# A change to a kernel

A Trainium2 kernel in Tile for eight cores. Each change is traced through the code before it is run; then its result is given, and at the end why.

## The inputs

From the reference program:

~~~python
kernel_name = 'mk_adaln_d1_jaxref_r8_c58ec4'
~~~

The reference program's inputs, by name, type and shape, before any split over the cores:

~~~text
L0_attn_x: bfloat16 [8, 512, 128]
L0_attn_wq: bfloat16 [1024, 128]
L0_attn_wk: bfloat16 [1024, 128]
L0_attn_wv: bfloat16 [1024, 128]
L0_attn_wo: bfloat16 [128, 1024]
L0_ffn_g_shared: bfloat16 [128]
L0_ffn_W1_s: bfloat16 [2, 128, 512]
L0_ffn_b1_s: bfloat16 [2, 512]
L0_ffn_W2_s: bfloat16 [2, 512, 128]
L0_ffn_b2_s: bfloat16 [2, 128]
L0_ffn_g_routed: bfloat16 [128]
L0_ffn_W1_r: bfloat16 [8, 128, 512]
L0_ffn_b1_r: bfloat16 [8, 512]
L0_ffn_W2_r: bfloat16 [8, 512, 128]
L0_ffn_b2_r: bfloat16 [8, 128]
L0_ffn_centroids: bfloat16 [128, 8]
L0_c: bfloat16 [8, 128]
L0_wmod: bfloat16 [128, 768]
~~~

## The kernel

This version passes the check below.

~~~python
from contextlib import ExitStack
from concourse import mybir, bass
import concourse.tile as tile
from concourse.masks import make_identity
AF = mybir.ActivationFunctionType
ALU = mybir.AluOpType
BF = mybir.dt.bfloat16
F32 = mybir.dt.float32
ET = mybir.EngineType
SHIFT = -40.0
PSUM = bass.MemoryType.PSUM
def input_shard_spec():
    b = ("core_a", "core_b", "hbm")
    return {"L0_attn_x": (b, None, None), "L0_c": (b, None)}
def bc(ap, shape):
    return ap.broadcast_to(shape)
def kernel(tc, ins, outs):
    nc = tc.nc
    out = outs[0]
    V, A, G, T = nc.vector, nc.scalar, nc.gpsimd, nc.tensor
    with ExitStack() as es:
        cp = es.enter_context(tc.tile_pool(name="const", bufs=1))
        wp = es.enter_context(tc.tile_pool(name="work", bufs=2))
        es.enter_context(tc.manual_schedule(engines={ET.PE, ET.Activation, ET.DVE, ET.Pool}))
        xin = ins["L0_attn_x"]
        X0 = cp.tile([128, 128], BF, name="X0")
        X1 = cp.tile([128, 3, 128], BF, name="X1")
        col = cp.tile([128, 3], BF, name="col")
        W3 = [cp.tile([128, 8, 128], BF, name=f"W{i}") for i in range(3)]
        wmA = cp.tile([128, 256], BF, name="wmA")
        wmB = cp.tile([128, 512], BF, name="wmB")
        wo = cp.tile([128, 1024], BF, name="wo")
        b1t = cp.tile([10, 512], BF, name="b1t")
        b2 = cp.tile([10, 128], BF, name="b2")
        cen = cp.tile([128, 8], BF, name="cen")
        W1 = cp.tile([128, 10, 512], BF, name="W1")
        W2 = cp.tile([128, 10, 4, 128], BF, name="W2")
        def xg(g):
            return X0[:] if g == 0 else X1[:, g - 1, :]
        def qkv(i, k):
            return dict(out=W3[i][:], in_=ins[k].rearrange("(b p) c -> p b c" if i == 2 else "(p b) c -> p b c", b=8))
        nc.sync.dma_start(out=X0[:], in_=xin[0].rearrange("(h q p) c -> q h p c", h=2, q=4)[0])
        nc.scalar.dma_start(out=col[:, 0:1], in_=ins["L0_c"].rearrange("a c -> c a"))
        G.dma_start(out=wmA[:], in_=ins["L0_wmod"][:, 0:256])
        nc.sync.dma_start(**qkv(0, "L0_attn_wq"))
        nc.sync.dma_start(**qkv(1, "L0_attn_wk"))
        nc.sync.dma_start(**qkv(2, "L0_attn_wv"))
        for hf in range(2):
            nc.sync.dma_start(out=X1[64 * hf:64 * hf + 64], in_=xin[0, 256 * hf + 64:256 * hf + 256, :].rearrange("(g p) c -> p g c", p=64))
        nc.sync.dma_start(out=wmB[:], in_=ins["L0_wmod"][:, 256:768])
        nc.sync.dma_start(out=wo[:], in_=ins["L0_attn_wo"][:, :])
        nc.sync.dma_start(out=col[:, 1:2], in_=ins["L0_ffn_g_shared"][:].rearrange("(c a) -> c a", a=1))
        nc.sync.dma_start(out=col[:, 2:3], in_=ins["L0_ffn_g_routed"][:].rearrange("(c a) -> c a", a=1))
        nc.sync.dma_start(out=cen[:], in_=ins["L0_ffn_centroids"][:, :])
        nc.sync.dma_start(out=b1t[0:2, :], in_=ins["L0_ffn_b1_s"][:, :])
        nc.sync.dma_start(out=b1t[2:10, :], in_=ins["L0_ffn_b1_r"][:, :])
        nc.sync.dma_start(out=W1[:, 0:2], in_=ins["L0_ffn_W1_s"].rearrange("e c h -> c e h"))
        nc.sync.dma_start(out=W1[:, 2:10], in_=ins["L0_ffn_W1_r"].rearrange("e c h -> c e h"))
        nc.sync.dma_start(out=W2[:, 0:2], in_=ins["L0_ffn_W2_s"].rearrange("e (p k) c -> p e k c", k=4))
        nc.sync.dma_start(out=W2[:, 2:10], in_=ins["L0_ffn_W2_r"].rearrange("e (p k) c -> p e k c", k=4))
        nc.sync.dma_start(out=b2[0:8, :], in_=ins["L0_ffn_b2_r"][:, :])
        nc.sync.dma_start(out=b2[8:10, :], in_=ins["L0_ffn_b2_s"][:, :])
        A.preload_act_table_set("natural_log_exp_and_others")
        warm = cp.tile([128, 512], BF, name="warm")
        V.memset(warm[:], 0.0)
        idf = cp.tile([128, 128], F32, name="idf")
        make_identity(nc, idf[:])
        idb = cp.tile([128, 128], BF, name="idb")
        G.tensor_copy(idb[:], idf[:])
        mhalf = cp.tile([128, 3, 1], F32, name="mhalf")
        G.memset(mhalf[:], -0.5)
        ebase = cp.tile([128, 8], F32, name="ebase")
        G.memset(ebase[:], 2.718281828459045)
        hT, QT, KT, VA, OT = [], [], [], [], []
        for g in range(4):
            hT.append(cp.tile([128, 128], BF, name=f"hT{g}"))
            QT.append(cp.tile([128, 2, 16, 32], BF, name=f"QT{g}"))
            KT.append(cp.tile([128, 2, 16, 32], BF, name=f"KT{g}"))
            VA.append(cp.tile([128, 2, 2, 4, 65], BF, name=f"VA{g}"))
            OT.append(cp.tile([128, 8, 128], BF, name=f"OT{g}"))
            G.memset(VA[g][:, :, :, :, 64:65], 1.0)
        WT = [cp.tile([128, 1024], BF, name=f"WT{i}") for i in range(3)]
        WoT = cp.tile([128, 8, 128], BF, name="WoT")
        mrow = cp.tile([128, 4, 128], F32, name="mrow")
        gbb = cp.tile([128, 128], BF, name="gbb")
        saca = cp.tile([128, 2], F32, name="saca")
        b1T = cp.tile([128, 4, 10], F32, name="b1T")
        cenf = cp.tile([128, 8], F32, name="cenf")
        Rall = cp.tile([128, 8, 2, 4, 1], F32, name="Rall")
        xT = cp.tile([128, 512], BF, name="xT")
        lg = cp.tile([128, 4, 8], F32, name="lg")
        pw = cp.tile([128, 4, 8], F32, name="pw")
        nl = cp.tile([128, 4, 8], F32, name="nl")
        bounce = nc.dram_tensor("bounce", [512, 128], F32)
        base4 = cp.tile([128, 4, 128], F32, name="base4")
        psI = tc.tile_pool(name="psI", bufs=1, space=PSUM)
        pi_ = psI.__enter__()
        bk = [pi_.tile([128, 512], F32, name=f"bk{i}") for i in range(8)]
        def mt(shape, dt, name):
            return pm_.tile(shape, dt, tag="m", name=name)
        def small(name, n=1):
            return wp.tile([128, n], F32, tag=name, name=name)
        def rstd_pool(var, eps, tag):
            e, r = small(tag + "e"), small(tag + "r")
            G.tensor_scalar(e[:], var, eps, None, op0=ALU.add)
            G.tensor_tensor(r[:], e[:], mhalf[:, 0], op=ALU.pow)
            return r
        def rstd_act(var, eps, tag):
            e, r = small(tag + "e"), small(tag + "r")
            A.activation(e[:], var, AF.Ln, bias=eps)
            A.activation(r[:], e[:], AF.Exp, scale=-0.5)
            return r
        def stats(x, mv):
            st = small("bs6", 6)
            V.bn_stats(st[:], x)
            V.bn_aggr(mv, st[:])
        def ln1_t(g, xn):
            pt = mt([128, 128], BF, "pt")
            T.transpose(pt[:], xn[:], idb[:])
            return pt
        def ln1_b(g, pt):
            V.tensor_scalar(hT[g][:], pt[:], saca[:, 1:2], saca[:, 0:1], op0=ALU.mult, op1=ALU.add)
        def wtr(i, pa, pb):
            for b in range(8):
                T.transpose((pa if b < 5 else pb)[:, 128 * (b % 5):128 * (b % 5) + 128], W3[i][:, b, :], idb[:])
        def wev(i, pa, pb):
            for cp_, p, lo, n in ((V.tensor_copy, pa, 0, 5), (A.copy, pb, 5, 3)):
                cp_(WT[i][:].rearrange("h (c b q) -> h b c q", b=8, c=16)[:, lo:lo + n], p[:, 0:128 * n].rearrange("h (b c q) -> h b c q", b=n, c=16))
        def qkm(g, i, half, pq):
            for c in range(8):
                pos = 4 * (c % 2) + c // 2
                for hf in range(2):
                    T.matmul(pq[64 * hf:64 * hf + 64, 64 * pos:64 * pos + 64], lhsT=WT[i][:, 64 * (8 * half + c):64 * (8 * half + c) + 64],
                             rhs=hT[g][:, 64 * hf:64 * hf + 64], start=True, stop=True)
        def qkc(g, i, half, pq, copy, pp=slice(0, 2), lo=0, hi=8):
            copy((QT, KT)[i][g][:, pp, 8 * half + lo:8 * half + hi, :], pq[:].rearrange("p (c q t) -> p q c t", c=8, q=2)[:, pp, lo:hi, :])
        def qk(g, i, half, copy):
            pq = mt([128, 512], F32, "pq")
            qkm(g, i, half, pq)
            qkc(g, i, half, pq, copy)
        def vproj(g, hf, copy):
            wv = WT[2][:].rearrange("p (i j r) -> p i j r", i=2, j=4)
            pv = mt([128, 512], F32, "pv")
            for pp in range(2):
                for j in range(4):
                    T.matmul(pv[32 * j:32 * j + 32, 256 * pp:256 * pp + 256], lhsT=hT[g][:, 64 * hf + 32 * pp:64 * hf + 32 * pp + 32],
                             rhs=wv[:, :, j, :], start=True, stop=True, tile_position=(0, 32 * j))
            copy(VA[g][:, hf, :, :, 0:64], pv[:].rearrange("p (a b d) -> p a b d", a=2, b=4))
        VS = {}
        def vfull(g, hf, copy):
            if hf == 0:
                VS[g] = wp.tile([128, 16, 65], BF, tag="VS", name="VS")
                G.memset(VS[g][:, :, 64:65], 1.0)
            if hf < 2:
                pv = mt([128, 512], F32, "pv")
                T.matmul(pv[:], lhsT=hT[g][:], rhs=WT[2][:, 512 * hf:512 * hf + 512], start=True, stop=True)
                copy(VS[g][:].rearrange("p (j k) d -> p j k d", j=4)[:, :, 2 * hf:2 * hf + 2, 0:64], pv[:].rearrange("p (j r d) -> p j r d", j=4, r=2))
            if hf == 2:
                vb = nc.dram_tensor(f"vb{g}", [128, 1040], BF)
                nc.sync.dma_start(out=vb[:, :], in_=VS[g][:].rearrange("p c d -> p (c d)"))
                for h in range(4):
                    nc.sync.dma_start(out=VA[g][:, h // 2, h % 2, :, :].rearrange("p k d -> p (k d)"),
                                      in_=vb[32 * h:32 * h + 32, :].rearrange("t (j x) -> j t x", j=4))
        St, Pt, Ot = {}, {}, {}
        def S_(n):
            q, jb = n // 4, n % 4
            g, pp = q // 2, q % 2
            S = St[n] = ps_.tile([128, 2, 512], F32, tag="s", name="S")
            for hd in range(2):
                T.matmul(S[:, hd, :], lhsT=KT[g][64 * hd:64 * hd + 64, pp, 4 * jb:4 * jb + 4, :],
                         rhs=QT[g][64 * hd:64 * hd + 64, pp, :, :], start=True, stop=True)
        def E_(n):
            P = Pt[n] = wp.tile([128, 2, 512], BF, tag="P", name="P", bufs=6)
            A.activation(P[:], St.pop(n)[:], AF.Exp, scale=0.125, bias=SHIFT)
        def AV_(n):
            q, jb = n // 4, n % 4
            g, pp = q // 2, q % 2
            if jb == 0:
                Ot[q] = po_.tile([128, 2, 512], F32, tag="o", name="O")
            P = Pt.pop(n)
            O = Ot[q][:, :, 0:260].rearrange("p h (b d) -> p h b d", b=4)
            if n > 23 and jb < 3:
                T.matmul(Ot[q][:, 0, 260:512], lhsT=idb[:], rhs=warm[:, 0:252], start=(jb == 0), stop=False, skip_group_check=True)
            for hd in range(2):
                for ib in range(4):
                    T.matmul(O[:, hd, ib, :], lhsT=P[:, hd, 128 * ib:128 * ib + 128], rhs=VA[g][:, hd, pp, jb, :],
                             start=(jb == 0 and ib == 0 and not (n > 23 and hd == 0)), stop=(jb == 3 and ib == 3), skip_group_check=True)
            if jb == 3:
                norm(q)
        Ons = {}
        def norm(q):
            O = Ot.pop(q)[:, :, 0:260].rearrange("p h (b d) -> p h b d", b=4)
            V.reciprocal(Rall[:, q], O[:, :, :, 64:65])
            On = Ons[q] = wp.tile([128, 2, 4, 64], BF, tag="On", name="On", bufs=4)
            V.tensor_mul(On[:], O[:, :, :, 0:64], bc(Rall[:, q], [128, 2, 4, 64]))
        def otr(q):
            g, pp = q // 2, q % 2
            pT = mt([128, 2, 2, 128], BF, "pT")
            for hd in range(2):
                for i2 in range(2):
                    T.transpose(pT[:, hd, i2, :], Ons[q][:, hd, 2 * i2:2 * i2 + 2, :], idb[:])
            dst = OT[g][:].rearrange("p k (h q t) -> p h k q t", h=2, q=2)[:, :, :, pp, :]
            V.tensor_copy(dst, pT[:].rearrange("p h i (c t) -> p h (i c) t", c=4))
        st = [dict() for _ in range(4)]
        def post1(g):
            py = st[g]["py"] = mt([128, 128], F32, "py")
            T.matmul(py[:], lhsT=idb[:], rhs=xg(g), start=True, stop=False)
            for k in range(8):
                T.matmul(py[:], lhsT=OT[g][:, k, :], rhs=WoT[:, k, :], start=False, stop=(k == 7))
        def post2(g):
            py = st[g]["py"]
            mv = small("mv", 2)
            stats(py[:], mv[:])
            x1 = st[g]["x1"] = wp.tile([128, 128], F32, tag="x1", name="x1")
            V.tensor_copy(x1[:], py[:])
            r = rstd_pool(mv[:, 1:2], 1e-5, "b")
            u = st[g]["u"] = wp.tile([128, 128], F32, tag="u", name="u")
            G.tensor_scalar(u[:], x1[:], mv[:, 0:1], r[:], op0=ALU.subtract, op1=ALU.mult)
            G.tensor_mul(u[:], u[:], mrow[:, 2, :])
            G.tensor_add(u[:], u[:], mrow[:, 1, :])
        def msq(u):
            junk = wp.tile([128, 128], F32, tag="junk", name="junk")
            ms = small("ms")
            V.tensor_tensor_reduce(junk[:], u[:], u[:], 1.0 / 128, 0.0, op0=ALU.mult, op1=ALU.add, accum_out=ms[:])
            return ms
        def post3(g):
            u = st[g]["u"]
            r2 = rstd_pool(msq(u)[:], 1.1920929e-07, "c")
            ur = st[g]["ur"] = wp.tile([128, 128], BF, tag="ur", name="ur")
            G.tensor_scalar(ur[:], u[:], r2[:], None, op0=ALU.mult)
        def post4(g):
            pt = mt([128, 128], BF, "ptu")
            T.transpose(pt[:], st[g]["ur"][:], idb[:])
            V.tensor_copy(xT[:].rearrange("c (h q t) -> c h q t", h=2, q=4)[:, :, g, :], pt[:].rearrange("c (h t) -> c h t", h=2))
        def post5(g):
            u, x1 = st[g]["u"], st[g]["x1"]
            pu = mt([128, 128], F32, "pu")
            T.transpose(pu[:], u[:], idf[:])
            uT = st[g]["uT"] = wp.tile([128, 128], F32, tag="uT", name="uT")
            V.tensor_copy(uT[:], pu[:])
            bs = wp.tile([128, 128], F32, tag="bs", name="bs")
            G.tensor_mul(bs[:], u[:], mrow[:, 3, :])
            G.tensor_add(bs[:], bs[:], x1[:])
            for hf in range(2):
                nc.sync.dma_start(out=bounce[256 * hf + 64 * g:256 * hf + 64 * g + 64, :], in_=bs[64 * hf:64 * hf + 64, :])
        def post6(g):
            pl = mt([128, 8], F32, "pl")
            T.matmul(pl[:], lhsT=st[g]["uT"][:], rhs=cenf[:], start=True, stop=True)
            V.tensor_copy(lg[:, g, :], pl[:])
            V.tensor_scalar(nl[:, g, :], lg[:, g, :], -1.0, 87.0, op0=ALU.mult, op1=ALU.min)
            if g == 2:
                A.activation(pw[:, 0:3, :], nl[:, 0:3, :], AF.Exp)
            elif g == 3:
                G.tensor_tensor(pw[:, g, :], ebase[:], nl[:, g, :], op=ALU.pow)
        def chain1(g):
            py = st[g]["py"]
            mv = small("mv", 2)
            stats(py[:], mv[:])
            r = rstd_pool(mv[:, 1:2], 1e-5, "b")
            tt = wp.tile([128, 128], F32, tag="tt", name="tt")
            V.scalar_tensor_tensor(tt[:], in0=py[:], scalar=mv[:, 0:1], in1=mrow[:, 2, :], op0=ALU.subtract, op1=ALU.mult)
            x1 = st[g]["x1"] = wp.tile([128, 128], F32, tag="x1", name="x1")
            V.tensor_copy(x1[:], py[:])
            st[g]["tt"], st[g]["r"] = tt, r
        def chain2(g):
            u = st[g]["u"] = wp.tile([128, 128], F32, tag="u", name="u")
            V.scalar_tensor_tensor(u[:], in0=st[g]["tt"][:], scalar=st[g]["r"][:], in1=mrow[:, 1, :], op0=ALU.mult, op1=ALU.add)
            st[g]["r2"] = rstd_pool(msq(u)[:], 1.1920929e-07, "c")
        def chain3(g):
            ur = st[g]["ur"] = wp.tile([128, 128], BF, tag="ur", name="ur")
            V.tensor_scalar(ur[:], st[g]["u"][:], st[g]["r2"][:], None, op0=ALU.mult)
        def warmup(k, n=512):
            for _ in range(k):
                T.matmul(bk[7][:, 0:n], lhsT=warm[:, 0:128], rhs=warm[:, 0:n], start=True, stop=True)
        warmup(7)
        mv0 = cp.tile([128, 2], F32, name="mv0")
        stats(X0[:], mv0[:])
        r0 = rstd_act(mv0[:, 1:2], 1e-5, "a")
        cf = small("cf")
        sl = small("sl")
        shl = cp.tile([128, 2], BF, name="shl")
        V.tensor_scalar(cf[:], col[:, 0:1], -87.0, None, op0=ALU.max)
        A.activation(sl[:], cf[:], AF.Exp, scale=-1.0)
        xn0 = wp.tile([128, 128], BF, tag="xn0", name="xn0")
        V.tensor_scalar(xn0[:], X0[:], mv0[:, 0:1], r0[:], op0=ALU.subtract, op1=ALU.mult)
        V.tensor_scalar(sl[:], sl[:], 1.0, None, op0=ALU.add)
        V.reciprocal(sl[:], sl[:])
        V.tensor_scalar(cf[:], col[:, 0:1], 1.0, None, op0=ALU.mult)
        V.tensor_scalar(shl[:, 0:1], sl[:], cf[:], None, op0=ALU.mult)
        V.scalar_tensor_tensor(shl[:, 1:2], in0=sl[:], scalar=cf[:], in1=shl[:, 0:1], op0=ALU.mult, op1=ALU.subtract)
        pt0 = bk[0][:].bitcast(BF)
        T.transpose(pt0[:, 0:128], xn0[:], idb[:])
        pm = bk[1]
        pwb = [bk[i][:].bitcast(BF) for i in range(2, 6)]
        wtr(0, pwb[0], pwb[1])
        warmup(2)
        for k in range(2):
            for q in range(2):
                T.matmul(pm[:, k:k + 1], lhsT=wmA[:, 128 * k:128 * k + 128], rhs=shl[:, q:q + 1], start=(q == 0), stop=(q == 1))
        wev(0, pwb[0], pwb[1])
        V.tensor_copy(saca[:, 0:1], pm[:, 0:1])
        V.tensor_scalar(saca[:, 1:2], pm[:, 1:2], 1.0, None, op0=ALU.add)
        V.tensor_scalar(hT[0][:], pt0[:, 0:128], saca[:, 1:2], saca[:, 0:1], op0=ALU.mult, op1=ALU.add)
        wtr(1, pwb[2], pwb[3])
        qkm(0, 0, 0, bk[6])
        qkm(0, 0, 1, bk[7])
        wev(1, pwb[2], pwb[3])
        qkc(0, 0, 0, bk[6], V.tensor_copy, slice(0, 1))
        qkc(0, 0, 1, bk[7], A.copy, slice(0, 1))
        qkm(0, 1, 0, bk[0])
        qkm(0, 1, 1, bk[1])
        qkc(0, 1, 0, bk[0], V.tensor_copy, slice(0, 1))
        qkc(0, 0, 1, bk[7], A.copy, slice(1, 2))
        qkc(0, 0, 0, bk[6], A.copy, slice(1, 2))
        qkc(0, 1, 1, bk[1], V.tensor_copy, slice(0, 1))
        qkc(0, 1, 0, bk[0], V.tensor_copy, slice(1, 2))
        qkc(0, 1, 1, bk[1], V.tensor_copy, slice(1, 2))
        psI.__exit__(None, None, None)
        pm_ = es.enter_context(tc.tile_pool(name="psM", bufs=2, space=PSUM, reuse_waits="tile"))
        psO = tc.tile_pool(name="psO", bufs=1, space=PSUM, reuse_waits="tile", side="right")
        po_ = psO.__enter__()
        psS = tc.tile_pool(name="psS", bufs=2, space=PSUM, reuse_waits="tile")
        ps_ = psS.__enter__()
        def wvt():
            p2 = mt([128, 1024], BF, "pw2")
            for b in range(8):
                T.transpose(p2[:, 128 * b:128 * b + 128], W3[2][:, b, :], idb[:])
            V.tensor_copy(WT[2][:], p2[:])
        S_(0)
        E_(0)
        S_(1)
        bg = {n: [] for n in range(33)}
        mvs = cp.tile([128, 3, 2], F32, name="mvs")
        r13 = cp.tile([128, 3, 1], F32, name="r13")
        xns = [cp.tile([128, 128], BF, name=f"xn{g}") for g in range(1, 4)]
        def ln1_next(gs, E):
            for g in gs:
                stats(X1[:, g, :], mvs[:, g, :])
            r = r13[:, gs[0]:gs[-1] + 1]
            G.tensor_scalar(r, mvs[:, gs[0]:gs[-1] + 1, 1:2], 1e-5, None, op0=ALU.add)
            G.tensor_tensor(r, r, mhalf[:, 0:len(gs)], op=ALU.pow)
            return lambda: [E.tensor_scalar(xns[g][:], X1[:, g, :], mvs[:, g, 0:1], r13[:, g], op0=ALU.subtract, op1=ALU.mult) for g in gs]
        def late_const():
            prow = mt([128, 512], F32, "prow")
            for q in range(2):
                T.matmul(prow[:], lhsT=bc(shl[:, q:q + 1], [128, 128]), rhs=wmB[:], start=(q == 0), stop=(q == 1))
            return prow
        def late_sign():
            for k in (0, 3):
                m = mrow[:, k, :]
                ge = wp.tile([128, 128], F32, tag="ge", name="ge")
                lt = wp.tile([128, 128], F32, tag="lt", name="lt")
                hi = wp.tile([128, 128], F32, tag="hi", name="hi")
                lo = wp.tile([128, 128], F32, tag="lo", name="lo")
                G.tensor_scalar(ge[:], m, 0.0, None, op0=ALU.is_ge)
                G.tensor_scalar(lt[:], m, 0.0, None, op0=ALU.is_lt)
                G.tensor_scalar(hi[:], m, 0.25, None, op0=ALU.max)
                G.tensor_scalar(lo[:], m, -0.25, None, op0=ALU.min)
                G.tensor_mul(ge[:], ge[:], hi[:])
                G.tensor_mul(lt[:], lt[:], lo[:])
                G.tensor_add(m, ge[:], lt[:])
            G.tensor_scalar(mrow[:, 2, :], mrow[:, 2, :], 1.0, None, op0=ALU.add)
            G.tensor_copy(gbb[:], mrow[:, 3, :])
        def late_b1():
            p = mt([128, 4, 10], BF, "pb1")
            for k in range(4):
                T.transpose(p[:, k, :], b1t[:].rearrange("e (p k) -> e k p", k=4)[:, k, :], idb[0:10, 0:10])
            V.tensor_copy(b1T[:], p[:])
            G.tensor_copy(cenf[:], cen[:])
        def w1s(e0, e1):
            V.tensor_scalar(W1[:, e0:e1], W1[:, e0:e1], col[:, 1 + (e0 >= 2):2 + (e0 >= 2)], None, op0=ALU.mult)
        def w2s(e):
            V.tensor_mul(W2[:, e], W2[:, e], bc(gbb[:].rearrange("p (a c) -> p a c", a=1), [128, 4, 128]))
        def b2s():
            G.tensor_mul(b2[:], b2[:], gbb[0:10, :])
        def add(n, f, *a):
            bg[n].append(lambda: f(*a))
        def hTn(g):
            ln1_b(g, ln1_t(g, xns[g - 1]))
        def ga_wo(h):
            p = mt([128, 512], BF, "pwo")
            for k in range(4):
                T.transpose(p[:, 128 * k:128 * k + 128], wo[:, 512 * h + 128 * k:512 * h + 128 * k + 128], idb[:])
            V.tensor_mul(WoT[:, 4 * h:4 * h + 4], p[:].rearrange("p (k c) -> p k c", k=4), bc(mrow[:, 0:1, :], [128, 4, 128]))
        C = V.tensor_copy
        later = []
        def D(dst, src):
            later.append(lambda: A.copy(dst, src))
        ctx = {}
        add(0, lambda: ctx.__setitem__("x1", ln1_next([0], V)))
        add(0, wvt)
        add(1, vproj, 0, 0, D)
        add(1, lambda: ctx["x1"]())
        add(2, vproj, 0, 1, C)
        add(2, hTn, 1)
        add(3, lambda: D(mrow[:], late_const()[:].rearrange("p (k c) -> p k c", k=4)))
        add(3, lambda: ln1_next([1, 2], G)())
        add(4, qk, 1, 0, 0, C)
        add(4, qk, 1, 0, 1, D)
        add(5, late_sign)
        add(5, qk, 1, 1, 0, C)
        add(6, otr, 0)
        add(6, qk, 1, 1, 1, C)
        add(7, vproj, 1, 0, D)
        add(8, hTn, 2)
        add(8, vproj, 1, 1, C)
        add(10, ga_wo, 0)
        add(11, ga_wo, 1)
        add(14, hTn, 3)
        add(14, late_b1)
        for g in (1, 2):
            b = 8 * g
            add(b + (g == 1), vfull, g + 1, 0, D)
            add(b + 1, vfull, g + 1, 1, C)
            add(b + 2 + (g == 1), vfull, g + 1, 2, None)
            add(b + 2, qk, g + 1, 0, 0, C)
            add(b + 3, qk, g + 1, 0, 1, C)
            add(b + 4, qk, g + 1, 1, 0, D)
            add(b + 5, qk, g + 1, 1, 1, C)
        for q in range(1, 7):
            bg[4 * q + 5].insert(0, lambda q=q: otr(q))
        for g, t in enumerate(((14, 15, 18, 20, 22, 23), (22, 23, 25, 26, 28, 29), (26, 27, 28, 29, 30, 31))):
            add(t[0], post1, g)
            bg[t[1]].insert(0, lambda g=g: chain1(g))
            add(t[2], chain2, g)
            add(t[3], chain3, g)
            bg[t[4]].insert(0, lambda g=g: (post4(g), post5(g)))
            add(t[5], post6, g)
        add(24, w1s, 0, 1)
        add(25, w1s, 2, 4)
        add(27, b2s)
        avs = {3: [0], 4: [1, 2], 5: [3], 6: [4, 5], 9: [], 10: [8, 9]}
        for n in range(7, 32):
            avs.setdefault(n, [n - 1])
        for n in range(33):
            if n == 32:
                AV_(31)
                for f in bg[n]:
                    f()
                break
            if n + 1 < 32 and n > 0:
                S_(n + 1)
            if n > 0:
                E_(n)
            for f in later:
                f()
            later.clear()
            for k in avs.get(n, []):
                AV_(k)
            for f in bg[n]:
                f()
        psS.__exit__(None, None, None)
        psH = es.enter_context(tc.tile_pool(name="psH", bufs=4, space=PSUM, reuse_waits="tile"))
        acc = cp.tile([128, 4, 128], F32, name="acc")
        G4 = cp.tile([128, 4, 10], F32, name="G4")
        gT = cp.tile([10, 512], F32, name="gT")
        gTb = cp.tile([10, 512], BF, name="gTb")
        GTs, Ys = {}, {}
        ORD = [0, 2, 3, 4, 5, 6, 7, 8, 9, 1]
        def up(i, lo=0, hi=256, rep=1):
            e, hb = ORD[i // 4], i % 4
            if i not in GTs:
                GTs[i] = wp.tile([128, 512], BF, tag="gl", name="gl", bufs=18)
            n = hi - lo
            H = psH.tile([128, 2, n], F32, tag="h", name="H")
            for _ in range(rep):
                T.matmul(H[:], lhsT=W1[:, e, :].rearrange("c (p k) -> c k p", k=4)[:, hb, :],
                         rhs=xT[:].rearrange("c (h t) -> c h t", h=2)[:, :, lo:hi], start=True, stop=True)
            A.activation(GTs[i][:].rearrange("p (h t) -> p h t", h=2)[:, :, lo:hi], H[:], AF.Gelu, bias=b1T[:, hb, e:e + 1])
        def down(i):
            k, hb = i // 4, i % 4
            e = ORD[k]
            if hb == 0:
                Ys[k] = psY.tile([128, 4, 128], F32, tag="y", name="Y")
            for t in range(4):
                T.matmul(Ys[k][:, t, :], lhsT=GTs[i][:].rearrange("h (p t) -> h t p", t=4)[:, t, :], rhs=W2[:, e, hb, :],
                         start=(hb == 0 and t == 0), stop=(hb == 3 and t == 3), skip_group_check=True)
        def router():
            sc = wp.tile([128, 4, 8], F32, tag="sc", name="sc")
            m8 = wp.tile([128, 4, 8], F32, tag="m8", name="m8")
            mk = wp.tile([128, 4, 8], F32, tag="mk", name="mk")
            sm = wp.tile([128, 4, 1], F32, tag="sm", name="sm")
            gt = wp.tile([128, 4, 10], F32, tag="gt", name="gt")
            V.memset(gt[:, :, 8:10], 1.0)
            for g in range(4):
                V.max(m8[:, g, :], lg[:, g, :])
            V.tensor_tensor(mk[:], lg[:], bc(m8[:, :, 1:2], [128, 4, 8]), op=ALU.is_ge)
            V.tensor_scalar(sc[:], pw[:], 1.0, None, op0=ALU.add)
            V.reciprocal(sc[:], sc[:])
            V.reduce_sum(sm[:], sc[:], axis=mybir.AxisListType.X)
            V.tensor_mul(mk[:], mk[:], sc[:])
            V.reciprocal(sm[:], sm[:])
            V.tensor_mul(gt[:, :, 0:8], mk[:], bc(sm[:], [128, 4, 8]))
            return gt
        def router1(gt):
            pg = mt([10, 4, 128], F32, "pg")
            for g in range(4):
                T.transpose(pg[:, g, :], gt[:, g, :], idf[:])
            V.tensor_copy(gT[:].rearrange("e (h q t) -> e q h t", h=2, q=4), pg[:].rearrange("e q (h t) -> e q h t", h=2))
            G.tensor_copy(gTb[:], gT[:])
        def router2():
            p4 = mt([128, 4, 10], F32, "p4")
            for t in range(4):
                T.transpose(p4[:, t, :], gT[:].rearrange("e (p t) -> e t p", t=4)[:, t, :], idf[0:10, 0:10])
            V.tensor_copy(G4[:], p4[:])
        def bias2():
            pb = mt([128, 4, 128], F32, "pb")
            for t in range(4):
                T.matmul(pb[:, t, :], lhsT=gTb[:].rearrange("e (p t) -> e t p", t=4)[:, t, :], rhs=b2[:], start=True, stop=True)
            V.tensor_add(acc[:], acc[:], pb[:])
        def combine(k):
            e = ORD[k]
            for t in range(4):
                V.scalar_tensor_tensor(acc[:, t, :], in0=Ys[k][:, t, :], scalar=G4[:, t, e - 2:e - 1], in1=acc[:, t, :], op0=ALU.mult, op1=ALU.add)
        ones = cp.tile([128, 1], BF, name="ones")
        G.memset(ones[:], 1.0)
        okh = cp.tile([128, 64], BF, name="okh")
        okl = cp.tile([128, 64], BF, name="okl")
        cnt = cp.tile([1, 1], F32, name="cnt")
        flag = cp.tile([1, 1], mybir.dt.int32, name="flag")
        def guard0():
            R = Rall[:].rearrange("p q h b a -> p (q h b a)")
            G.tensor_scalar(okh[:], R, 1e25, None, op0=ALU.is_le)
            G.tensor_scalar(okl[:], R, 1e-30, None, op0=ALU.is_ge)
            G.tensor_mul(okh[:], okh[:], okl[:])
        def guard1():
            pk = guard["pk"] = mt([1, 64], F32, "pk")
            T.matmul(pk[:], lhsT=ones[:], rhs=okh[:], start=True, stop=True)
        def guard2():
            V.reduce_sum(cnt[:], guard["pk"][:], axis=mybir.AxisListType.X)
            V.tensor_scalar(flag[:], cnt[:], 8191.5, None, op0=ALU.is_lt)
        guard = {}
        NE = 10
        for i in range(4):
            up(i, 0, 192)
        otr(7)
        post1(3)
        chain1(3)
        for i in range(4, NE):
            up(i, 0, 192, 2 if i < NE - 2 else 4)
        w1s(4, 5)
        chain2(3)
        post5(3)
        w1s(5, 6)
        w2s(0)
        w2s(2)
        chain3(3)
        post6(3)
        post4(3)
        psO.__exit__(None, None, None)
        psY = es.enter_context(tc.tile_pool(name="psY", bufs=2, space=PSUM, side="right", reuse_waits="tile"))
        for i in range(NE):
            up(i, 192, 256, 2)
            if i == 4:
                nc.sync.dma_start(out=base4[:], in_=bounce[:, :].rearrange("(p t) c -> p t c", t=4))
                w2s(3)
        L = 6
        for i in range(NE, 40 + L):
            if i < 40:
                up(i)
            if i == NE:
                for j in range(NE - L):
                    down(j)
                V.tensor_copy(acc[:], Ys[0][:])
                gt = router()
                guard0()
            down(i - L)
            k = (i - L) // 4
            if (i - L) % 4 == 1:
                if k + 2 < 10:
                    w2s(ORD[k + 2])
                if k + 4 < 10:
                    w1s(ORD[k + 4], ORD[k + 4] + 1)
            if i == 12:
                router1(gt)
            if i == 18:
                guard1()
            if i == 24:
                guard2()
            if i == 15:
                router2()
                combine(1)
            if i == 17:
                bias2()
            if (i - L) % 4 == 3:
                if 1 < k < 9:
                    combine(k)
                if k == 5:
                    V.tensor_add(acc[:], acc[:], base4[:])
        OB = [cp.tile([128, 2, 128], BF, name=f"OB{h}") for h in range(2)]
        def final():
            for h in range(2):
                V.tensor_add(OB[h][:], Ys[9][:, 2 * h:2 * h + 2, :], acc[:, 2 * h:2 * h + 2, :])
        final()
        def exact_pair(q):
            g, pp = q // 2, q % 2
            On = Ons[q] = wp.tile([128, 2, 4, 64], BF, tag="On", name="On", bufs=4)
            for hd in range(2):
                for ib in range(4):
                    hs = slice(64 * hd, 64 * hd + 64)
                    S = psH.tile([128, 512], F32, tag="h", name="Sx")
                    T.matmul(S[:], lhsT=QT[g][hs, pp, 4 * ib:4 * ib + 4, :], rhs=KT[g][hs, pp, :, :], start=True, stop=True)
                    mx, ls = small("mx"), small("ls")
                    V.reduce_max(mx[:], S[:], axis=mybir.AxisListType.X)
                    V.tensor_scalar(mx[:], mx[:], -0.125, None, op0=ALU.mult)
                    P = wp.tile([128, 512], BF, tag="Px", name="Px")
                    A.activation(P[:], S[:], AF.Exp, scale=0.125, bias=mx[:], accum_out=ls[:])
                    V.reciprocal(ls[:], ls[:])
                    pT = mt([128, 4, 128], BF, "pPT")
                    for jb in range(4):
                        T.transpose(pT[:, jb, :], P[:, 128 * jb:128 * jb + 128], idb[:])
                    PT = wp.tile([128, 4, 128], BF, tag="PTx", name="PTx")
                    V.tensor_copy(PT[:], pT[:])
                    O = psY.tile([128, 64], F32, tag="y", name="Ox")
                    for jb in range(4):
                        T.matmul(O[:], lhsT=PT[:, jb, :], rhs=VA[g][:, hd, pp, jb, 0:64], start=(jb == 0), stop=(jb == 3))
                    V.tensor_scalar(On[:, hd, ib, :], O[:], ls[:], None, op0=ALU.mult)
            otr(q)
        def exact():
            for g in range(4):
                exact_pair(2 * g)
                exact_pair(2 * g + 1)
                post1(g)
                chain1(g)
                chain2(g)
                chain3(g)
                post4(g)
                post5(g)
                post6(g)
            nc.sync.dma_start(out=base4[:], in_=bounce[:, :].rearrange("(p t) c -> p t c", t=4))
            gt = router()
            router1(gt)
            router2()
            GTs.clear()
            for k in range(10):
                for hb in range(4):
                    up(4 * k + hb)
                for hb in range(4):
                    down(4 * k + hb)
                if k == 0:
                    V.tensor_add(acc[:], Ys[0][:], base4[:])
                    bias2()
                elif k < 9:
                    combine(k)
            final()
        bad = nc.values_load(flag[0:1, 0:1], min_val=0, max_val=1)
        with tc.If(bad > 0):
            exact()
        every = [cp.tile([128, 8, 256], BF, name=f"every{h}") for h in range(2)]
        with tc.collective(replica_groups=[list(range(8))], shared_outs=[e[:] for e in every], sems=2) as cc:
            for h in range(2):
                cc.remote_dma_broadcast_einops(every[h][:], OB[h][:].rearrange("p g c -> p (g c)"), remote_sem=cc.sems[h], repeat="R p f -> S p R f")
            for h in range(2):
                cc.wait_inc(cc.sems[h], 16, acquire=[every[h][:]])
        for h in range(2):
            nc.sync.dma_start(out=out.rearrange("b (p t) c -> p b t c", t=4)[:, :, 2 * h:2 * h + 2, :], in_=every[h][:].rearrange("p b (t c) -> p b t c", t=2))
~~~

## The check

Each version is built for the chip and then run in the instruction-level simulator with its race detector on. The run must end, and the outputs must be finite and agree with the reference within bounds. A version can fail by a data race, a semaphore race, a deadlock, NaN or inf, wrong values, a read of memory that it has not written, or a refusal by the build. The simulator fills memory that was never written with NaN and refuses most reads of bytes that still belong to an earlier tile. Tile gives a tile its slot at its first write; tiles of one tag take their slots in the order in which the code first writes them, while other ready work may be reordered; a deadlock over slots is found when the kernel is built.

## Change 1, to the kernel above

~~~diff
--- before.py
+++ after.py
@@ -172,21 +172,29 @@
         def E_(n):
             P = Pt[n] = wp.tile([128, 2, 512], BF, tag="P", name="P", bufs=6)
             A.activation(P[:], St.pop(n)[:], AF.Exp, scale=0.125, bias=SHIFT)
-        def AV_(n):
+        done = {}
+        def AV_(n, o):
             q, jb = n // 4, n % 4
             g, pp = q // 2, q % 2
-            if jb == 0:
+            if q not in Ot:
                 Ot[q] = po_.tile([128, 2, 512], F32, tag="o", name="O")
-            P = Pt.pop(n)
+                done[q] = set()
+            P = Pt[n]
             O = Ot[q][:, :, 0:260].rearrange("p h (b d) -> p h b d", b=4)
-            if n > 23 and jb < 3:
-                T.matmul(Ot[q][:, 0, 260:512], lhsT=idb[:], rhs=warm[:, 0:252], start=(jb == 0), stop=False, skip_group_check=True)
-            for hd in range(2):
-                for ib in range(4):
-                    T.matmul(O[:, hd, ib, :], lhsT=P[:, hd, 128 * ib:128 * ib + 128], rhs=VA[g][:, hd, pp, jb, :],
-                             start=(jb == 0 and ib == 0 and not (n > 23 and hd == 0)), stop=(jb == 3 and ib == 3), skip_group_check=True)
-            if jb == 3:
+            for ib in range(4):
+                for hd in range(2):
+                    r = 64 * (hd ^ o)
+                    first = hd not in done[q]
+                    done[q].add(hd)
+                    T.matmul(O[:, hd, ib, :], lhsT=P[r:r + 64, hd, 128 * ib:128 * ib + 128], rhs=VA[g][r:r + 64, hd, pp, jb, :],
+                             start=first, stop=False, skip_group_check=True)
+            done[q].add((n, o))
+            if len(done[q]) == 10:
                 norm(q)
+        def fence(q):
+            V.tensor_copy(wp.tile([1, 2, 4, 1], F32, tag="fn", name="fn")[:], Ot[q][0:1, :, 0:260].rearrange("p h (b d) -> p h b d", b=4)[:, :, :, 64:65])
+        def sep(q):
+            T.matmul(Ot[q][:, 0, 260:512], lhsT=idb[:], rhs=warm[:, 0:252], start=False, stop=False, skip_group_check=True)
         Ons = {}
         def norm(q):
             O = Ot.pop(q)[:, :, 0:260].rearrange("p h (b d) -> p h b d", b=4)
@@ -399,7 +407,6 @@
         add(4, qk, 1, 0, 1, D)
         add(5, late_sign)
         add(5, qk, 1, 1, 0, C)
-        add(6, otr, 0)
         add(6, qk, 1, 1, 1, C)
         add(7, vproj, 1, 0, D)
         add(8, hTn, 2)
@@ -411,15 +418,15 @@
         for g in (1, 2):
             b = 8 * g
             add(b + (g == 1), vfull, g + 1, 0, D)
-            add(b + 1, vfull, g + 1, 1, C)
-            add(b + 2 + (g == 1), vfull, g + 1, 2, None)
-            add(b + 2, qk, g + 1, 0, 0, C)
+            add(b + 2, vfull, g + 1, 1, C)
+            add(b + 3, vfull, g + 1, 2, None)
+            add(b + 1 + (g == 1), qk, g + 1, 0, 0, D)
             add(b + 3, qk, g + 1, 0, 1, C)
-            add(b + 4, qk, g + 1, 1, 0, D)
-            add(b + 5, qk, g + 1, 1, 1, C)
-        for q in range(1, 7):
-            bg[4 * q + 5].insert(0, lambda q=q: otr(q))
-        for g, t in enumerate(((14, 15, 18, 20, 22, 23), (22, 23, 25, 26, 28, 29), (26, 27, 28, 29, 30, 31))):
+            add(b + 4, qk, g + 1, 1, 0, C)
+            add(b + 5, qk, g + 1, 1, 1, D)
+        for q in range(7):
+            bg[4 * q + 6 + (q == 0) - (q == 5)].insert(0, lambda q=q: otr(q))
+        for g, t in enumerate(((14, 15, 18, 20, 22, 23), (22, 23, 24, 26, 28, 29), (26, 27, 28, 29, 30, 31))):
             add(t[0], post1, g)
             bg[t[1]].insert(0, lambda g=g: chain1(g))
             add(t[2], chain2, g)
@@ -429,15 +436,20 @@
         add(24, w1s, 0, 1)
         add(25, w1s, 2, 4)
         add(27, b2s)
-        avs = {3: [0], 4: [1, 2], 5: [3], 6: [4, 5], 9: [], 10: [8, 9]}
-        for n in range(7, 32):
-            avs.setdefault(n, [n - 1])
-        for n in range(33):
-            if n == 32:
-                AV_(31)
-                for f in bg[n]:
-                    f()
-                break
+        ph = {n: [] for n in range(33)}
+        for q in range(2, 8):
+            b = 4 * q
+            for n, ks in ((2, (0, 1)), (3, (0, 1, 2)), (4, (2, 3)), (5, (3,))):
+                if b + n < 33:
+                    ph[b + n] += [b + k for k in ks]
+        ph[4] += [0, 1, 2]
+        ph[5] += [0, 1, 2, 3]
+        ph[6] += [3]
+        ph[7] += [4, 5]
+        ph[8] += [4, 5, 6, 7]
+        ph[9] = [6, 7]
+        ph[25].remove(23)
+        for n in range(32):
             if n + 1 < 32 and n > 0:
                 S_(n + 1)
             if n > 0:
@@ -445,8 +457,16 @@
             for f in later:
                 f()
             later.clear()
-            for k in avs.get(n, []):
-                AV_(k)
+            for k in sorted(ph[n]):
+                AV_(k, n % 2)
+            if n == 24:
+                fence(5)
+                AV_(23, 1)
+            for q in {k // 4 for k in ph[n]}:
+                if q in Ot:
+                    fence(q)
+            if n > 25 and n // 4 - (n % 4 < 2) in Ot:
+                sep(n // 4 - (n % 4 < 2))
             for f in bg[n]:
                 f()
         psS.__exit__(None, None, None)
@@ -531,6 +551,13 @@
             V.tensor_scalar(flag[:], cnt[:], 8191.5, None, op0=ALU.is_lt)
         guard = {}
         NE = 10
+        AV_(30, 0)
+        AV_(31, 0)
+        for f in bg[32]:
+            f()
+        sep(7)
+        fence(7)
+        AV_(31, 1)
         for i in range(4):
             up(i, 0, 192)
         otr(7)
~~~

### Trace

1. Hunks in the diff's order.
 - `AV_(n, o)`: K is cut into two 64-row halves, `r = 64 * (hd ^ o)`. `done[q]` counts, start is `first`, stop is always False, and `Pt.pop` becomes `Pt[n]`. It touches the two PSUM banks of tag "o".
 - `fence(q)`: DVE reads one partition of both "o" banks into the new tag "fn". `sep(q)`: a K=128 zero matmul into columns 260:512 of bank 0.
 - `otr(0)` leaves `bg[6]`. The `vfull`/`qk` slots for g=2,3 move and swap C with D, the `otr` slots move, and `chain2(1)` goes from 25 to 24.
 - `avs` becomes `ph`, and the loop ends at 31 with fences and seps inside it.
 - After `NE = 10`: `AV_(30,0)`, `AV_(31,0)`, `sep(7)`, `fence(7)`, `AV_(31,1)`.

2. Does every (n, o) occur exactly once? Parity of n gives o.
 - q=0: `ph[4]`=[0,1,2] (o=0), `ph[5]`=[0,1,2,3] (o=1), `ph[6]`=[3] (o=0). All eight are present.
 - q=1: 7 has [4,5] (o=1), 8 has [4..7] (o=0), 9 has [6,7] (o=1). Eight.
 - q=2: 10 has [8,9], 11 has [8,9,10], 12 has [10,11], 13 has [11]. Eight. q=3, 4 and 6 follow this pattern.
 - q=5: 22, 23, 24 as usual; `ph[25].remove(23)` leaves [] and `AV_(23, 1)` runs at n=24. Eight.
 - q=7: 30 has [28,29], 31 has [28,29,30], and the tail gives (30,0), (31,0), (31,1). Eight.
 `done[q]` holds 0, 1 and eight tuples, so `len(done[q]) == 10` fires on the last call only. Numbers and tuples cannot collide.

3. Is the sum right? For hd=0, o=0 uses rows 0:64 and o=1 uses 64:128; for hd=1 they swap. `lhsT=P[r:r + 64, ...]` and `rhs=VA[g][r:r + 64, ...]` start at the same partition, as the K=64 operands of `S_` do. The two halves add up to the full contraction.

4. Accumulate bits. The first matmul per hd has start=True, and each hd has its own 2 KiB bank. M=128, so all four quadrants' bits clear. ib=1..3 then find clear bits and overwrite; later calls add. This is the Trainium skill's PSUM idiom: `first_mm` only on the first matmul of the bank, with disjoint columns after it. stop=False everywhere is harmless on the chip, because the PSUM page measured no effect of `last_mm`. `skip_group_check=True` stands on all of these matmuls.

5. Can two row tiles write one bank at once? Inside one call, hd=0 and hd=1 use different rows but different banks. The calls of `ph[n]` within one n share o, so in them each bank sees one row tile. Between n and n+1 the row tile of a bank flips, and queue order alone is not enough there: the Trainium skill's PSUM page says different row tiles on one bank collide. `fence(q)` runs after the AV calls of n for each q still in `Ot`. It reads column 64 of every ib and both hd, so DVE waits for all eight last matmuls. The next phase's first matmul, `O[:, hd, 0, :]`, covers a column the fence read and must wait for it. Flips covered: 4-5, 5-6, 7-8, 8-9, 10-11-12-13, and so on. n=24 has an explicit `fence(5)` before `AV_(23, 1)`. 31 to tail: `fence(7)` at n=31. Tail flip: `fence(7)` before `AV_(31, 1)`. Every flip is closed.

6. `sep`. n=26, 27, 28 give q=6; n=29 gives 6, already popped; n=30, 31 give 7. It comes after the fence, and its bank is the one the fence read, so the bank-level dependency orders DVE before PE. Its start=False write adds zero, or overwrites with zero, outside 0:260. Next into bank 0 is a K=64 matmul with no fence in between. Is that a row-tile collision? `sep` occupies all 128 rows, so a 64-row matmul shares rows with it and is no independent tile beside it. At n=28 to 29, `S_(30)` and bg matmuls also stand between. In the tail `AV_(31, 0)` precedes `sep(7)` directly, again with shared rows. The skill's measured collision is between different row tiles of one tiling mode, which this pair is not. How a checker treats a change of mode is not stated, so a small doubt remains.

7. Slot of tag "o" (bufs=1). A new q's first write needs the old q's readers done. Last call and first call: q0 6, q1 7; q1 9, q2 10; q2 13, q3 14; q4 21, q5 22; q5 24, q6 26; q6 29, q7 30. `norm` always stands earlier in code, and no fence or sep on a popped q follows, since both test `in Ot`. No cycle.

8. Slots of P (bufs=6). E_(n) reuses P(n-6). Last uses: P0, P1, P2 at 5, P3 at 6, P4 and P5 at 8, P6 and P7 at 9; later k=b at b+3, b+1 at b+3, b+2 at b+4, b+3 at b+5 (P23 at 24). So each last use is at most k+5, before E_(k+6). The tightest is P0: use at 5, `E_(6)` at 6. Keeping `Pt[n]` in the dict adds no access. Each AV also follows its exp: `AV_(7,0)` at 8, `E_(7)` at 7; `AV_(3,1)` at 5.

9. Moved producers.
 - g=2: `vfull(2,0,D)` at 9 is flushed at 10, `vfull(2,1)` is at 10, the DMA of `VS` at 11, first read of `VA[2]` at 18. qk at 10 (D), 11, 12, 13 (D, flushed at 14); `S_(16)` is issued at 15.
 - g=3: vfull 16 (flushed 17), 18, DMA at 19, read at 26. qk at 17, 19, 20, 21 (flushed 22); `S_(24)` at 23. `hTn(3)` at 14 comes first.
 - `otr`: q0..q6 at 7, 10, 14, 18, 22, 25, 30; norms at 6, 9, 13, 17, 21, 24, 29. `post1(0)` at 14, `post1(1)` at 22, `post1(2)` at 26 follow their `otr` pairs; at 22 `otr(4)` is earlier in the list and belongs to OT[2].
 - `chain2(1)` at 24 follows `chain1(1)` at 23; `chain3(1)` at 26. "u" slots: u(0) is last read at 22, u(2) is written at 28.

10. Tag "m" (bufs=2) with deferred copies. D tiles stand last in their lists: 10 ends with `qk(2,0,0,D)`, and 9, 13, 16, 17, 21 hold only the D tile. They are flushed in the next iteration before its bg allocations. `py` of post1 at 14, 22, 26 is read by `chain1` at the front of 15, 23, 27. No third tile is in the way.

11. `fence` operands: DVE reads PSUM fp32 [1,2,4,1] and writes SBUF of the same shape, legal. All read columns are written by the first call. "fn" costs tens of bytes. Between fence and the next AV, DVE's earlier bg work depends only on earlier PE work, so no cycle forms.

12. Tail. `psS.__exit__` follows `E_(31)`; `psH` takes the four banks that `psS` held. `bg[32]` is empty. `norm(7)` precedes `otr(7)`, and `psO.__exit__` comes later.

13. No fault was found. The riskiest new access is the flip of row tiles in one "o" bank, closed by `fence(q)` reading `[:, :, :, 64:65]`; the leftover doubt is the mode change around `sep`. The forecast is a pass.

Verdict before the run: it passes the check (chance of passing: 75 in 100).

### Result

The version passed the check.

## Why change 1 passed

A near version failed with a data race:

~~~text
concourse.bass_interp.WorkerRaceCondition: Worker process crashed during simulation: 1 (exit code 1), 2 (exit code 1), 3 (exit code 1), 4 (exit code 1), 5 (exit code 1), 6 (exit code 1), 7 (exit code 1), 8 (exit code 1)
[cut]
~~~

From that version to this one:

~~~diff
--- before.py
+++ after.py
@@ -461,5 +461,5 @@
                 AV_(k, n % 2)
             if n == 24:
-                sep(5)
+                fence(5)
                 AV_(23, 1)
             for q in {k // 4 for k in ph[n]}:
~~~

The two versions differ at n=24. There the loop issues `AV_(22, 0)` and `AV_(23, 0)`, then, after that one line, `AV_(23, 1)`. Since `r = 64 * (hd ^ o)`, each "o" bank changes its 64-row half: the hd=0 bank from rows 0:64 to 64:128, the hd=1 bank from 64:128 to 0:64. The deciding rule is on the Trainium skill's PSUM page: different row tiles may not write one bank at the same time, and software must order them.

`fence(5)` supplies that order. Its `V.tensor_copy` reads column 64 of every ib in both banks, so DVE waits for the earlier matmuls, and each bank's next `O[:, hd, 0, :]` write waits for DVE.

The near version puts `sep(5)` there and failed with `WorkerRaceCondition`. `sep` is itself a TensorE matmul, so it adds queue order only, and it writes `Ot[q][:, 0, 260:512]`, the hd=0 bank alone. Nothing then stands in the hd=1 bank between the two halves. The likely pair is a matmul of `AV_(23, 0)` with one of `AV_(23, 1)` in the same "o" bank; the cut message does not name it. The other phase flips within one q have a fence between them too.

The trace in hindsight. The forecast was right. Step 5 decided it: it named the row-tile flip and singled out "n=24 has an explicit `fence(5)` before `AV_(23, 1)`", the very line whose loss makes the near version race. Two reasons are put too widely, though their conclusions hold. Step 7 says that fence and sep both test `in Ot`, but not all calls do: the explicit `fence(5)` and the tail's `sep(7)` and `fence(7)` test nothing and are safe because they stand before the last call of their q. Step 11 says that DVE's earlier work depends only on PE, but `chain2` also waits for Pool through `st[g]["r"]`; that Pool work is earlier too, so there is still no cycle. Step 6 left open whether a checker accepts a 128-row `sep` next to 64-row matmuls in one bank without a fence; the pass settles that for this checker, at the seps of n=26, 27, 28, 30 and 31 and in the tail. For the chip that pairing is not run; step 6 rested there on a reading of shared rows rather than a stated rule.

When a contraction is split into row halves that accumulate in one PSUM bank, check at every change of half that something makes TensorE wait for the earlier half in each bank written: an access by another engine, which waits for the earlier half and for which the later half waits, or a wait or an explicit drain; another TensorE matmul did not suffice here.
